# A change to a kernel

A Trainium2 kernel in raw Bass. Each change is traced through the code before it is run; then its result is given, and at the end why.

## The inputs

The reference program's inputs, by name, type and shape:

~~~text
L0_attn_x: float32 [16, 512, 256]
L0_attn_Wq: float32 [512, 256]
L0_attn_Wkv_down: float32 [64, 256]
L0_attn_Wk_up: float32 [512, 64]
L0_attn_Wv_up: float32 [512, 64]
L0_attn_Wo: float32 [256, 512]
L0_ffn_w_gate: float32 [704, 256]
L0_ffn_w_up: float32 [704, 256]
L0_ffn_w_down: float32 [256, 704]
~~~

## The kernel

This version passes the check below. Parts that the changes do not touch are left out, as marked.

~~~python
from contextlib import ExitStack
import concourse.bass as bass
from concourse import mybir
ALU = mybir.AluOpType
ACT = mybir.ActivationFunctionType
AX = mybir.AxisListType
F32 = mybir.dt.float32
F32R = mybir.dt.float32r
U32 = mybir.dt.uint32
BF16 = mybir.dt.bfloat16
P = 128
BLOCK = 16
EXPONENT = 0x7F800000
MAGIC = 1.5 * 2.0 ** 22
MAGIC_SQUARE = (2.0 ** 22 / 6) ** 0.5
MAGIC_LEAST = 2.0 ** 24 / 3
LEAST_SCALE = 1e-12
SHRINK = 1.0 + 2.0 ** -22
LN_EPS = 1e-5
SCALE_STEPS = 4
ROUND_STEPS = 3
class At:
    def __init__(self, c, k=0, i=None):
        self.c, self.k, self.i = c, k, i
    def plus(self, d):
        return At(self.c + d, self.k, self.i)
    def over(self, n):
        return At(self.c // n, self.k // n, self.i)
    def times(self, n, d=0):
        return At(self.c * n + d, self.k * n, self.i)
    def value(self):
        return self.c if self.i is None else self.i * self.k + self.c
    def n(self, per=1, add=0):
        return self.times(per, add).value()
    def any(self, per=1, add=0):
        return self.i is not None or self.c * per + add > 0
    def within(self, n):
        return self.i is not None or 0 <= self.c < n
def transformer_layer(nc, x, Wq, Wkv_down, Wk_up, Wv_up, Wo, w_gate, w_up, w_down, out):
    B, T, D = x.shape
    R = Wkv_down.shape[0]
    HD = Wq.shape[0]
    DH = 64
    H = HD // DH
    I = w_gate.shape[0]
    PAIRS = H // 2
    QH = 4
    QR = P // 4
    CH = T // P
    KD = D // P
    HALF = I // 2
    IB = [(a, min(P, HALF - a)) for a in range(0, HALF, P)]
    NB = len(IB)
    SLOTS = B * H
    assert R == DH == 64 and H == 2 * CH and T == 512 and KD == 2 and HALF % BLOCK == 0 and NB == 3
    assert B % 2 == 0 and B >= 6
    with ExitStack() as ctx:
        def sb(name, shape, dt=F32):
            return ctx.enter_context(nc.sbuf_tensor(name, shape, dt))
        def sem(name):
            return ctx.enter_context(nc.semaphore(name))
        x_in = sb("x_in", [P, 2, CH, D])
        acc = sb("acc", [P, 2, CH, D])
        xn = sb("xn", [P, 2, D])
        xq = sb("xq", [P, 2, D])
        xt_hi = sb("xt_hi", [P, 2, 2 * KD, T], F32R)
        xt_lo = sb("xt_lo", [P, 2, 2 * KD, T], F32R)
        lat = sb("lat", [P, 2, T], F32R)
        lat1 = sb("lat1", [R + 1, 2, T], F32R)
        lat_tok = sb("lat_tok", [P, 2, CH, R])
        q_hi = sb("q_hi", [P, QH, T], F32R)
        q_lo = sb("q_lo", [R + 1, QH, T], F32R)
        qp_hi = sb("qp_hi", [P, T], F32R)
        qp_lo = sb("qp_lo", [P, T], F32R)
        with nc.sbuf_tensor("weights_in", [P, 3 * CH * T], F32) as stage:
            pflat = stage[:, :]
        probs = sb("probs", [P, 2, CH, T])
        on_hi = sb("on_hi", [P, PAIRS, T], F32R)
# ... lines 79 to 92 left out
        NBH, NBX = HALF // BLOCK, D // BLOCK
# ... lines 94 to 106 left out
        row_max = sb("row_max", [P, 2, CH])
        neg_max = sb("neg_max", [CH, 2, P], F32R)
# ... lines 109 to 115 left out
        NR = -(-I // P)
# ... lines 117 to 126 left out
        wo_w = key_sum[:, :, :]
        o1 += PAIRS * P
        wo_t = pflat[:, o1:o1 + PAIRS * D].rearrange("p (n d) -> p n d", d=D)
        inv_rows = nc.dram_tensor("inv_rows", (2, 4, T // 2), F32).ap()
        def psum(name):
            return ctx.enter_context(nc.psum_tensor(name, [P, 512], F32))
        mx = [psum("mx0"), psum("mx1")]
        st = [psum("st0"), psum("st1")]
        po = psum("po")
        m0, m1, m2 = psum("m0"), psum("m1"), psum("m2")
        x_loaded = [[sem(f"x_loaded{b}{c}") for c in range(CH)] for b in range(2)]
        w_loaded = sem("w_loaded")
        f_loaded = [sem(f"{w}_loaded") for w in ("gate", "up", "down")]
        ones_ready = sem("ones_ready")
        const_ready = sem("const_ready")
        zeroed = sem("zeroed")
# ... lines 143 to 166 left out
        lat_hi_done = sem("lat_hi_done")
        lat_lo_done = sem("lat_lo_done")
# ... lines 169 to 175 left out
        q_lo_placed = [sem(f"q_lo_placed{b}") for b in range(2)]
        mx_psum = sem("mx_psum")
        mx_taken = sem("mx_taken")
        mt_psum = sem("mt_psum")
        neg_done = sem("neg_done")
        neg_placed = [sem(f"neg_placed{b}") for b in range(2)]
# ... lines 182 to 213 left out
        def next_chunk(t):
            n = t.plus(11).over(2)
            return n if t.c % 2 and n.within(B * CH) else None
        def norm_chunk(t):
            return next_chunk(t.plus(3))
        def q_pair(t):
            m = t.plus(3).over(2)
            return m if t.c % 2 and m.within(B * PAIRS) else None
        def lat_seq(t):
            s = t.over(H).plus(1)
            return s if t.c % H == 4 and s.within(B) else None
        def ltok_seq(t):
            s = t.over(H).plus(1)
            return s if t.c % H == 6 and s.within(B) else None
        def weighed_pair(t):
            m = t.plus(-2).over(2)
            return m if t.c % 2 == 0 and m.within(B * PAIRS) else None
        def scaled_pair(t):
            m = t.plus(-3).over(2)
            return m if t.c % 2 and m.within(B * PAIRS) else None
        def split_pair(t):
            return weighed_pair(t.plus(-2))
        def down_chunk(t):
            n = t.plus(-5).over(2)
            return n if t.c % 2 and n.within(B * CH) else None
        def wov_half(t):
            s = t.over(H).plus(-1)
            m = s.times(2, t.c % H - 2)
            return m if t.c % H in (2, 3) and m.within(B * 2) else None
        LEAD = [At(c) for c in range(-14, 0)]
        TAIL = [At(SLOTS + c) for c in range(6)]
        def lead_slots(slot):
            for t in LEAD:
                slot(t)
        def all_slots(eng, slot):
            for c in range(SLOTS):
                slot(At(c))
            for t in TAIL:
                slot(t)
        def early_jobs():
            yield ("lat", None, P, KD * P, wl_hi[:, :, :].rearrange("p k c -> p (k c)"),
                   wl_lo[:, :, :].rearrange("p k c -> p (k c)"), 1.0)
            for k in range(KD):
                yield ("qk", k, P, H * R, wqk_hi[:, k, :], wqk_lo[:, k, :], DH ** -0.5)
            for m in range(0, PAIRS, 2):
                yield ("wo_t", m, P, 2 * D, wo_t[:, m:m + 2, :].rearrange("p a d -> p (a d)"), None, 1.0)
            for m in range(0, PAIRS, 2):
                yield ("ov", m, P, 2 * D, wov_hi[:, m:m + 2, :].rearrange("p a d -> p (a d)"),
                       wov_lo[:, m:m + 2, :].rearrange("p a d -> p (a d)"), 1.0)
        def late_jobs():
            for w, off in ((gate_w, 0), (up_w, I)):
                for n in range(0, NR, 4):
                    for k in range(KD):
                        rows = min(4 * P, I - n * P)
                        a = off + n * P
                        yield ("gu", (w, k, n, rows), P, rows, wgu_hi[:, k, a:a + rows], wgu_lo[:, k, a:a + rows], 1.0)
            for j in range(2):
                for n, (a, w) in enumerate(IB):
                    yield ("down", (j * HALF + a, w), w, D, wd_hi[0:w, j, n, :], wd_lo[0:w, j, n, :], 0.5)
        spare = aflat[:, (NR + 1) * D:(NR + 1) * D + 8 * NBH].rearrange("p (r k b) -> p r k b", r=2, k=4)
        w_small = [h_small[:, 0, :, :], h_small[:, 1, :, :], spare[:, 0, :, :], spare[:, 1, :, :]]
        def w_set(n):
            return h_norm if n % 2 == 0 else on[:, :]
        EARLY = list(early_jobs())
        JOBS = EARLY + list(late_jobs())
        WBANKS = [st[0], st[1], po, m0]
        LOWS = [sum(job[5] is not None for job in JOBS[:n]) for n in range(len(JOBS) + 1)]
        def lead_work(t):
            i = t.c + 12
            if i < 0:
                return range(0), range(0)
            quants = (min(2 * i, len(WQUANT)), min(2 * i + 2, len(WQUANT)))
            last = [0] * 7 + [len(EARLY)] + [len(EARLY) + 8] * 2 + [len(JOBS)] * 2
            return range(*quants), range(last[i - 1] if i else 0, last[i])
        WQUANT = []
# ... lines 289 to 294 left out
        def _(sp):
            def load_x(s, c):
                if s.c >= 2:
                    sp.wait_ge(xn_done, s.plus(-2).n(CH, c + 1))
                sp.dma_start(x_in[:, s.c % 2, c, :], x[s.value(), c * P:(c + 1) * P, :]).then_inc(x_loaded[s.c % 2][c], 16)
            load_x(At(0), 0)
            full = (I // P) * P
            for n, (dst, src) in enumerate(((gate_w, w_gate), (up_w, w_up))):
                sp.dma_start(dst[:, 0:I // P, :], src[0:full, :].rearrange("(n p) d -> p n d", p=P)).then_inc(f_loaded[n], 16)
                sp.dma_start(dst[0:I - full, I // P, :], src[full:I, :]).then_inc(f_loaded[n], 16)
            for c in range(1, CH):
                load_x(At(0), c)
            sp.dma_start(wq_w, Wq.rearrange("(n p) d -> p n d", p=P)).then_inc(w_loaded, 16)
            sp.dma_start(wo_w, Wo.rearrange("(n p) e -> p n e", p=P)).then_inc(w_loaded, 16)
            for u in range(2):
                sp.dma_start(latw[u * R:(u + 1) * R, :], Wkv_down).then_inc(w_loaded, 16)
            sp.wait_ge(zeroed, 1)
            for u in range(2):
                for dst, src in ((wk_bd, Wk_up), (wv_bd, Wv_up)):
                    sp.dma_start(dst[u * DH:(u + 1) * DH, :, u * R:(u + 1) * R],
                                 src.rearrange("(n u p) r -> u p n r", u=2, p=DH)[u]).then_inc(w_loaded, 16)
            sp.dma_start(down_w, w_down.rearrange("(n p) i -> p n i", p=P)).then_inc(f_loaded[2], 16)
            def place_query(m, u):
                h = 2 * m.c % QH + u
                sp.wait_ge(q_hi_done, m.n(1, 1))
                if u and m.over(2).any():
                    sp.wait_ge(st_psum, m.n(2 * CH, -2 * CH))
                for v in range(2):
                    sp.dma_start(q_hi[v * R:(v + 1) * R, h, :].bitcast(F32), qp_hi[u * R:(u + 1) * R, :].bitcast(F32)).then_inc(q_hi_placed[u], 16)
                sp.wait_ge(q_lo_done, m.n(1, 1))
                sp.dma_start(q_lo[0:R, h, :].bitcast(F32), qp_lo[u * R:(u + 1) * R, :].bitcast(F32)).then_inc(q_lo_placed[u], 16)
            def slot(t):
                m = scaled_pair(t)
                if m is not None:
                    sp.wait_ge(inv_done, m.n(1, 1))
                    sp.dma_start(inv_rows[m.c % 2], inv_den[0:P:QR, m.c % 2, :]).then_inc(inv_stored, 16)
                u = t.plus(1)
                if u.within(SLOTS):
                    sp.wait_ge(neg_done, u.n(1, 1))
                    sp.dma_start(q_lo[R:R + 1, u.c % QH, :].bitcast(F32), neg_max[:, u.c % 2, :].bitcast(F32)).then_inc(neg_placed[u.c % 2], 16)
                if m is not None:
                    sp.wait_ge(inv_stored, m.n(16, 16))
                    for v in range(2):
                        sp.dma_start(inv_b[v * R:(v + 1) * R, :],
                                     inv_rows[m.c % 2, 2 * v:2 * v + 2, :].rearrange("k q -> (k q)").unsqueeze(0).broadcast_to([R, T])).then_inc(inv_spread, 16)
                m = wov_half(t.plus(-1))
                if m is not None:
                    s, j = m.over(2), m.c % 2
                    if t.i is None:
                        sp.wait_ge(out_done, m.n(1, 1))
                    sp.dma_start(out[s.value(), j * 2 * P:(j + 1) * 2 * P, :].rearrange("(c p) d -> p c d", p=P),
                                 acc[:, s.c % 2, 2 * j:2 * j + 2, :]).then_inc(out_stored[s.c % 2][j], 16)
                m = q_pair(t)
                if m is not None:
                    place_query(m, 0)
                d = t.over(2)
                if t.c % 2 == 0 and d.within(B * CH):
                    s, c = d.over(CH), d.c % CH
                    if d.c == 0:
                        sp.wait_ge(w_psum, len(JOBS))
                        sp.wait_ge(wq_done, len(WQUANT))
                    if s.c >= 2:
                        sp.wait_ge(out_stored[s.c % 2][c // 2], s.over(2).n(16))
                    sp.dma_start(acc[:, s.c % 2, c, :], x[s.value(), c * P:(c + 1) * P, :]).then_inc(res_loaded[c], 16)
                n = t.plus(19).over(2)
                if t.c % 2 and CH <= n.c < B * CH:
                    load_x(n.over(CH), n.c % CH)
                if m is not None:
                    place_query(m, 1)
            lead_slots(slot)
            all_slots(sp, slot)
            for b in range(2):
                for j in range(2):
                    sp.wait_ge(out_stored[b][j], 16 * B // 2)
        @block.gpsimd
        def _(pool):
# ... lines 371 to 376 left out
            def blocks(ap):
                return ap.rearrange("p (b e) -> p b e", e=BLOCK)
            def times_blocks(dst, src, per_block):
                rows, cols = src.shape
                return pool.tensor_tensor(blocks(dst), blocks(src),
                                          per_block.unsqueeze(2).broadcast_to([rows, cols // BLOCK, BLOCK]), ALU.mult)
            def weight_norm(q):
                w, rows, cols = WQUANT[q]
                if q >= 2:
                    pool.wait_ge(wq_done, q - 1)
                pool.wait_ge(w_scales, SCALE_STEPS * (q + 1))
                times_blocks(w_set(q)[0:rows, 0:cols], w[0:rows, :], w_small[q % 4][0:rows, 3, 0:cols // BLOCK]).then_inc(w_norm_done, 1)
            def weights(t, half):
                for q in lead_work(t)[0][half:half + 1]:
                    w, rows, cols = WQUANT[q]
                    if q == 0:
                        weight_norm(0)
                    if q + 1 < len(WQUANT):
                        weight_norm(q + 1)
                    ratio = w_set(q)[0:rows, 0:cols]
                    pool.wait_ge(w_round, q + 1)
                    pool.tensor_tensor(ratio, ratio, w_magic[0:rows, q % 2, 0:cols], ALU.subtract).then_inc(w_grid, 1)
                    pool.wait_ge(w_grid, q + 1)
                    times_blocks(w[0:rows, :], ratio, w_small[q % 4][0:rows, 1, 0:cols // BLOCK]).then_inc(wq_done, 1)
            def add_keys(t, kc):
                total, last = key_sum[:, t.c % 2, :], probs[:, t.c % 2, kc, :]
                pool.wait_ge(exp_done, t.n(CH, kc + 1))
                if kc == 1:
                    if t.over(2).any():
                        pool.wait_ge(den_psum, t.over(2).n())
                    first = probs[:, t.c % 2, 0, :]
                else:
                    pool.wait_ge(sum_step, t.n(CH - 1, kc - 1))
                    first = total
                pool.tensor_tensor(total, first, last, ALU.add).then_inc(sum_step, 1)
            def slot(t):
                w = t.plus(-1)
                if w.within(SLOTS):
                    add_keys(w, 3)
                m = split_pair(t)
                if m is not None:
                    pool.wait_ge(on_hi_done, m.n(1, 1))
                    pool.tensor_tensor(on_lo[:, m.c % PAIRS, :], on[:, :], on_hi[:, m.c % PAIRS, :].bitcast(F32),
                                       ALU.subtract).then_inc(on_lo_done, 1)
                if w.within(SLOTS):
                    pool.wait_ge(h_magic_done, w.n(1, 1))
                    if w.any(1, -1):
                        pool.wait_ge(ht_psum, w.n(1, -1))
                    pool.tensor_tensor(h_norm[:, :], h_norm[:, :], h_magic[:, :], ALU.add).then_inc(h_round, 1)
                    pool.wait_ge(h_round, w.n(1, 1))
                    pool.tensor_tensor(h_norm[:, :], h_norm[:, :], h_magic[:, :], ALU.subtract).then_inc(h_grid, 1)
                    pool.wait_ge(h_grid, w.n(1, 1))
                    times_blocks(hq[:, w.c % 2, 0:HALF], h_norm[:, :], h_small[:, w.c % 2, 1, :]).then_inc(hq_done, 1)
                n = norm_chunk(w)
                if n is not None:
                    pool.wait_ge(x_magic_done, n.n(1, 1))
                    if n.any(1, -1):
                        pool.wait_ge(xt_psum, n.n(1, -1))
                    pool.tensor_tensor(x_norm[:, :], x_norm[:, :], x_magic[:, :], ALU.add).then_inc(x_round, 1)
                    pool.wait_ge(x_round, n.n(1, 1))
                    pool.tensor_tensor(x_norm[:, :], x_norm[:, :], x_magic[:, :], ALU.subtract).then_inc(x_grid, 1)
                    pool.wait_ge(x_grid, n.n(1, 1))
                    times_blocks(xq[:, n.c % 2, :], x_norm[:, :], x_small[:, n.c % 2, 1, :]).then_inc(xq_done, 1)
                n = norm_chunk(t)
                if n is not None:
                    pool.wait_ge(stats_step, n.n(4, 4))
                    pool.tensor_tensor(rstd[:, n.c % 2, 1:2], rstd[:, n.c % 2, 0:1], minus_half[:, :],
                                       ALU.pow).then_inc(rstd_step, 1)
                if t.i is None and t.c < 0:
                    weights(t, 0)
                if t.within(SLOTS):
                    if t.any():
                        pool.wait_ge(hq_done, t.n())
                    pool.wait_ge(h_scales, t.n(SCALE_STEPS, SCALE_STEPS))
                    times_blocks(h_norm[:, :], hid[:, t.c % 2, :], h_small[:, t.c % 2, 3, :]).then_inc(h_norm_done, 1)
                if n is not None:
                    if n.any():
                        pool.wait_ge(xq_done, n.n())
                    pool.wait_ge(x_scales, n.n(SCALE_STEPS, SCALE_STEPS))
                    times_blocks(x_norm[:, :], xn[:, n.c % 2, :], x_small[:, n.c % 2, 3, :]).then_inc(x_norm_done, 1)
                if t.i is None and t.c < 0:
                    weights(t, 1)
                if t.within(SLOTS):
                    add_keys(t, 1)
                    add_keys(t, 2)
# ... lines 462 to 464 left out
        def _(act):
            def jobs(numbers):
                for n in numbers:
                    _, _, rows, cols, hi, _, factor = JOBS[n]
                    act.wait_ge(w_psum, n + 1)
                    act.activation(hi, WBANKS[n % 4][0:rows, 0:cols], ACT.Copy, scale=factor).then_inc(w_hi_done, 1)
            def weights(t, half):
                for q in lead_work(t)[0][half:half + 1]:
                    w, rows, cols = WQUANT[q]
                    square = hid[0:rows, q % 2, 0:cols]
                    act.wait_ge(w_norm_done, q + 1)
                    act.activation(square, w_set(q)[0:rows, 0:cols], ACT.Square, scale=MAGIC_SQUARE).then_inc(w_square, 1)
                    act.wait_ge(w_square, q + 1)
                    if q >= 2:
                        act.wait_ge(w_grid, q - 1)
                    act.activation(w_magic[0:rows, q % 2, 0:cols], square, ACT.Copy, bias=MAGIC_LEAST).then_inc(w_magic_done, 1)
            def slot(t):
                def exp(kc):
                    if t.within(SLOTS):
                        act.wait_ge(st_psum, t.n(CH, kc + 1))
                        if t.over(2).any(CH, kc + 1 - CH):
                            act.wait_ge(pv_done, t.over(2).n(CH, kc + 1 - CH))
                        if kc == 0 and t.any(CH - 1, 1 - CH):
                            act.wait_ge(sum_step, t.n(CH - 1, 1 - CH))
                        act.activation(probs[:, t.c % 2, kc, :], st[kc % 2][:, :], ACT.Exp).then_inc(exp_done, 1)
                if t.within(SLOTS):
                    act.wait_ge(gate_psum, t.n(1, 1))
                    if t.any(1, -1):
                        act.wait_ge(h_norm_done, t.n(1, -1))
                    act.activation(hid[:, t.c % 2, :], m1[:, 0:HALF], ACT.Tanh, scale=0.5).then_inc(tanh_done, 1)
                u = t.plus(1)
                if u.within(SLOTS):
                    act.wait_ge(mt_psum, u.n(1, 1))
                    if u.over(2).any(16):
                        act.wait_ge(neg_placed[u.c % 2], u.over(2).n(16))
                    act.activation(neg_max[:, u.c % 2, :], m2[0:CH, NB * P:(NB + 1) * P], ACT.Copy, scale=-1.0).then_inc(neg_done, 1)
                u = t.plus(-2)
                if u.within(SLOTS):
                    act.wait_ge(ht_psum, u.n(1, 1))
                    act.activation(ht_hi[:, u.c % 4, :, :], m2[:, 0:NB * P].rearrange("p (k q) -> p k q", k=NB),
                                   ACT.Copy).then_inc(ht_hi_done, 1)
                w = t.plus(-1)
                if w.within(SLOTS):
                    act.wait_ge(h_norm_done, w.n(1, 1))
                    act.activation(hid[:, w.c % 2, :], h_norm[:, :], ACT.Square, scale=MAGIC_SQUARE).then_inc(h_square, 1)
                    act.wait_ge(h_square, w.n(1, 1))
                    act.activation(h_magic[:, :], hid[:, w.c % 2, :], ACT.Copy, bias=MAGIC_LEAST).then_inc(h_magic_done, 1)
                n = norm_chunk(w)
                if n is not None:
                    act.wait_ge(x_norm_done, n.n(1, 1))
                    act.activation(xq[:, n.c % 2, :], x_norm[:, :], ACT.Square, scale=MAGIC_SQUARE).then_inc(x_square, 1)
                    act.wait_ge(x_square, n.n(1, 1))
                    act.activation(x_magic[:, :], xq[:, n.c % 2, :], ACT.Copy, bias=MAGIC_LEAST).then_inc(x_magic_done, 1)
                m = split_pair(t)
                if m is not None:
                    act.wait_ge(on_done, m.n(1, 1))
                    if m.over(PAIRS).any(2):
                        act.wait_ge(wov_psum, m.over(PAIRS).n(2))
                    act.activation(on_hi[:, m.c % PAIRS, :], on[:, :], ACT.Copy).then_inc(on_hi_done, 1)
                exp(0)
                m = q_pair(t)
                if m is not None:
                    act.wait_ge(q_psum, m.n(1, 1))
                    if m.any(1, -1):
                        for u in range(2):
                            act.wait_ge(q_hi_placed[u], m.n(2 * 16))
                    act.activation(qp_hi[:, :], m1[:, :], ACT.Copy).then_inc(q_hi_done, 1)
                exp(1)
                exp(2)
                exp(3)
                s = lat_seq(t)
                if s is not None:
                    act.wait_ge(lat_psum, s.n(1, 1))
                    act.activation(lat[:, s.c % 2, :], m1[:, :], ACT.Copy).then_inc(lat_hi_done, 1)
                    act.activation(lat1[0:R, s.c % 2, :], m1[0:R, :], ACT.Copy).then_inc(lat_hi_done, 1)
                n = next_chunk(t)
                if n is not None:
                    c, b = n.c % CH, n.over(CH).c % 2
                    act.wait_ge(xt_psum, n.n(1, 1))
                    act.activation(xt_hi[:, b, :, c * P:(c + 1) * P], m2[:, :].rearrange("p (k q) -> p k q", k=2 * KD),
                                   ACT.Copy).then_inc(xt_hi_done, 1)
                s = ltok_seq(t)
                if s is not None:
                    act.wait_ge(ltok_psum, s.n(1, 1))
                    act.activation(lat_tok[:, s.c % 2, :, 0:R], m1[:, :].rearrange("p (c r) -> p c r", c=CH)[:, :, 0:R],
                                   ACT.Copy).then_inc(ltok_part, 1)
            for t in LEAD:
                weights(t, 0)
# ... lines 553 to 557 left out
        def _(dve):
            def scales(src, small, step, done):
                rows, cols = src.shape
                b = src.rearrange("p (b e) -> p b e", e=BLOCK)
                least = 2 * LEAST_SCALE if step is h_scales else LEAST_SCALE
                dve.tensor_reduce(small[:, 0, :], b, AX.X, ALU.max, apply_absolute_value=True).then_inc(step, 1)
                dve.wait_ge(step, done.n(SCALE_STEPS, 1))
                dve.tensor_scalar(small[:, 2, :], small[:, 0, :], SHRINK / 6.0, SHRINK * least, ALU.mult, ALU.max).then_inc(step, 1)
                dve.tensor_scalar(small[:, 1, :], small[:, 0, :], 1.0 / 6.0, least, ALU.mult, ALU.max).then_inc(step, 1)
                dve.wait_ge(step, done.n(SCALE_STEPS, 2))
                dve.reciprocal(small[:, 3, :], small[:, 2, :]).then_inc(step, 1)
            def to_grid(a, e, step, done):
                dve.tensor_scalar(e.bitcast(U32), a.bitcast(U32), EXPONENT, None, ALU.bitwise_and).then_inc(step, 1)
                dve.wait_ge(step, done.n(ROUND_STEPS, 1))
                dve.tensor_scalar(e, e, 1.0, MAGIC, ALU.max, ALU.mult).then_inc(step, 1)
                dve.wait_ge(step, done.n(ROUND_STEPS, 2))
                dve.tensor_tensor(a, a, e, ALU.add).then_inc(step, 1)
            def jobs(numbers):
                for n in numbers:
                    _, _, rows, cols, hi, lo, factor = JOBS[n]
                    if lo is not None:
                        dve.wait_ge(w_hi_done, n + 1)
                        dve.scalar_tensor_tensor(lo, WBANKS[n % 4][0:rows, 0:cols], factor, hi.bitcast(F32),
                                                 ALU.mult, ALU.subtract).then_inc(w_lo_done, 1)
            def max_rows(t, qc):
                u = t.plus(2)
                if u.within(SLOTS):
                    dve.wait_ge(mx_psum, u.n(CH, qc + 1))
                    dve.tensor_reduce(row_max[:, u.c % 2, qc:qc + 1], mx[qc % 2][:, :], AX.X, ALU.max).then_inc(mx_taken, 1)
            def weight_scales(q):
                w, rows, cols = WQUANT[q]
                if q in (0, NR, 2 * NR):
                    dve.wait_ge(f_loaded[q // NR], 16 * (2 if q < 2 * NR else 1))
                if q >= 4:
                    dve.wait_ge(wq_done, q - 3)
                scales(w[0:rows, :], w_small[q % 4][0:rows, :, 0:cols // BLOCK], w_scales, At(q))
            def weights(t, half):
                for q in lead_work(t)[0][half:half + 1]:
                    w, rows, cols = WQUANT[q]
                    for a in range(q + 2 if q else 0, min(q + 3, len(WQUANT))):
                        weight_scales(a)
                    ratio = w_set(q)[0:rows, 0:cols]
                    dve.wait_ge(w_magic_done, q + 1)
                    dve.tensor_tensor(ratio, ratio, w_magic[0:rows, q % 2, 0:cols], ALU.add).then_inc(w_round, 1)
            def slot(t):
                n = norm_chunk(t)
# ... lines 604 to 610 left out
                    dve.bn_aggr(mean_var[:, b, :], stats[:, b, :]).then_inc(stats_step, 1)
                    dve.wait_ge(stats_step, n.n(4, 3))
                    dve.tensor_tensor(rstd[:, b, 0:1], mean_var[:, b, 1:2], rstd[:, b, 0:1], ALU.add).then_inc(stats_step, 1)
                if t.i is None and t.c < 0:
                    weights(t, 0)
                max_rows(t, 0)
                max_rows(t, 1)
                if t.within(SLOTS):
                    h = hid[:, t.c % 2, :]
                    dve.wait_ge(tanh_done, t.n(1, 1))
                    dve.scalar_tensor_tensor(h, h, 1.0, m1[:, 0:HALF], ALU.add, ALU.mult).then_inc(silu_done, 1)
                if t.within(SLOTS):
                    dve.wait_ge(up_psum, t.n(1, 1))
# ... lines 624 to 636 left out
                if m is not None:
                    dve.wait_ge(q_hi_done, m.n(1, 1))
                    if m.any():
                        for u in range(2):
                            dve.wait_ge(q_lo_placed[u], m.n(16))
                    dve.tensor_tensor(qp_lo[:, :], m1[:, :], qp_hi[:, :].bitcast(F32), ALU.subtract).then_inc(q_lo_done, 1)
                m = weighed_pair(t)
                if m is not None:
# ... lines 645 to 648 left out
                d = down_chunk(t)
                if d is not None:
                    a = acc[:, d.over(CH).c % 2, d.c % CH, :]
                    dve.wait_ge(res_loaded[d.c % CH], d.over(CH).n(16, 16))
                    dve.wait_ge(down_psum, d.n(1, 1))
                    dve.tensor_tensor(a, m0[:, 0:D], a, ALU.add).then_inc(down_taken, 1)
                max_rows(t, 2)
                max_rows(t, 3)
                m = scaled_pair(t)
                if m is not None:
                    dve.wait_ge(inv_spread, m.n(32, 32))
                    dve.wait_ge(pv_done, m.n(CH, CH))
                    if m.any():
                        dve.wait_ge(on_hi_done, m.n())
                        dve.wait_ge(on_lo_done, m.n())
                    dve.tensor_tensor(on[:, :], po[:, :], inv_b[:, :], ALU.mult).then_inc(on_done, 1)
                if n is not None:
# ... lines 666 to 670 left out
                    dve.wait_ge(xn_done, n.n(1, 1))
                    if n.any(1, -1):
                        dve.wait_ge(xq_done, n.n(1, -1))
                    scales(xn[:, b, :], x_small[:, b, :, :], x_scales, n)
                s = lat_seq(t)
                if s is not None:
                    dve.wait_ge(lat_hi_done, s.n(2, 1))
                    low = lat[R:P, s.c % 2, :]
                    dve.tensor_tensor(low, m1[R:P, :], low.bitcast(F32), ALU.subtract).then_inc(lat_lo_done, 1)
                if t.i is None and t.c < 0:
                    weights(t, 1)
                m = next_chunk(t)
                if m is not None:
# ... lines 684 to 694 left out
                s = ltok_seq(t)
                if s is not None:
                    whole = lat_tok[:, s.c % 2, :, 0:R]
                    dve.wait_ge(ltok_part, s.n(1, 1))
                    dve.tensor_tensor(whole, m1[:, :].rearrange("p (c r) -> p c r", c=CH)[:, :, R:P], whole,
                                      ALU.add).then_inc(ltok_done, 1)
            dve.memset(lat1[R:R + 1, :, :].bitcast(F32), 1.0).then_inc(ones_ready, 1)
            dve.memset(hq[:, :, HALF:NB * P], 0.0).then_inc(ones_ready, 1)
            dve.memset(ones[:, :], 1.0).then_inc(ones_ready, 1)
            dve.memset(wd_hi[:, :, NB - 1, :].bitcast(F32), 0.0).then_inc(ones_ready, 1)
            dve.memset(wd_lo[:, :, NB - 1, :].bitcast(F32), 0.0).then_inc(ones_ready, 1)
            for t in LEAD:
                js = lead_work(t)[1]
# ... lines 708 to 711 left out
        def _(pe):
            def limbs(dst, terms):
                ms = [m for lh, ll, rh, rl in terms for m in ((lh, rh), (lh, rl), (ll, rh))]
                for n, (a, b) in enumerate(ms):
                    last = pe.matmul(dst, a, b, start=(n == 0), stop=(n == len(ms) - 1))
                return last
            QUANTS = {}
# ... lines 719 to 724 left out
            def jobs(numbers):
                for n in numbers:
                    kind, index = JOBS[n][:2]
                    bank = WBANKS[n % 4]
                    if n == 0:
                        pe.wait_ge(const_ready, 3)
                        pe.wait_ge(w_loaded, 16 * 8)
                    if n in QUANTS:
                        pe.wait_ge(wq_done, QUANTS[n])
                    if n >= 4:
                        pe.wait_ge(w_hi_done, n - 3)
                        pe.wait_ge(w_lo_done, LOWS[n - 3])
                    if kind == "gu":
                        w, k, a, rows = index
                        for r in range(0, rows, P):
                            m = min(P, rows - r)
                            last = pe.transpose(bank[:, r:r + m], w[0:m, a + r // P, k * P:(k + 1) * P], ident[0:m, 0:m])
                    elif kind == "down":
                        a, w = index
                        for k in range(KD):
                            last = pe.transpose(bank[0:w, k * P:(k + 1) * P], down_w[:, k, a:a + w], ident[:, :])
                    elif kind == "lat":
                        for k in range(KD):
                            last = pe.transpose(bank[:, k * P:(k + 1) * P], latw[:, k * P:(k + 1) * P], ident[:, :])
                    elif kind == "qk":
                        for m in range(PAIRS):
                            last = pe.matmul(bank[:, m * P:(m + 1) * P], wq_w[:, m, index * P:(index + 1) * P],
                                             wk_bd[:, m, :], start=True, stop=True)
                    elif kind == "wo_t":
                        for m in range(2):
                            for k in range(KD):
                                last = pe.transpose(bank[:, m * D + k * P:m * D + (k + 1) * P],
                                                    wo_w[:, k, (index + m) * P:(index + m + 1) * P], ident[:, :])
                    else:
                        pe.wait_ge(w_hi_done, n - 1)
                        for m in range(2):
                            last = pe.matmul(bank[:, m * D:(m + 1) * D], wv_bd[:, index + m, :], wo_t[:, index + m, :],
                                             start=True, stop=True)
                    last.then_inc(w_psum, 1)
            def m0_free(t):
                if wov_half(t) is not None:
                    pe.wait_ge(out_done, wov_half(t).n(1, 1))
                elif down_chunk(t) is not None:
                    pe.wait_ge(down_taken, down_chunk(t).n(1, 1))
                elif t.within(SLOTS):
                    pe.wait_ge(hid_done, t.n(1, 1))
            def m1_free(t):
                if q_pair(t) is not None:
                    pe.wait_ge(q_lo_done, q_pair(t).n(1, 1))
                elif ltok_seq(t) is not None:
                    pe.wait_ge(ltok_done, ltok_seq(t).n(1, 1))
                elif lat_seq(t) is not None:
                    pe.wait_ge(lat_hi_done, lat_seq(t).n(2, 2))
                    pe.wait_ge(lat_lo_done, lat_seq(t).n(1, 1))
                elif t.within(SLOTS):
                    pe.wait_ge(silu_done, t.n(1, 1))
            def turned_taken(t):
                if t.plus(1).within(SLOTS):
                    pe.wait_ge(neg_done, t.n(1, 2))
                if t.plus(-2).within(SLOTS):
                    pe.wait_ge(ht_lo_done, t.n(1, -1))
            def m2_free(t):
                if next_chunk(t) is not None:
                    pe.wait_ge(xt_lo_done, next_chunk(t).n(1, 1))
                elif weighed_pair(t) is not None:
                    pe.wait_ge(inv_done, weighed_pair(t).n(1, 1))
                else:
                    turned_taken(t)
            def query_scores(t, qc):
                u = t.plus(2)
                if u.within(SLOTS):
                    s, m = u.over(H), u.over(2)
                    if qc == 0:
                        pe.wait_ge(q_hi_placed[u.c % 2], m.n(2 * 16, 2 * 16))
                        pe.wait_ge(lat_hi_done, s.n(2, 2))
                        pe.wait_ge(lat_lo_done, s.n(1, 1))
                    if u.any(CH, qc - 1):
                        pe.wait_ge(mx_taken, u.n(CH, qc - 1))
                    pe.matmul(mx[qc % 2][:, :], q_hi[:, u.c % QH, qc * P:(qc + 1) * P], lat[:, s.c % 2, :],
                              start=True, stop=True).then_inc(mx_psum, 1)
            def turn(t):
                u, w = t.plus(-2), t.plus(1)
                if u.within(SLOTS) or w.within(SLOTS):
                    m2_free(t.plus(-1))
                if u.within(SLOTS):
                    pe.wait_ge(hq_done, u.n(1, 1))
                    for k in range(NB):
                        last = pe.transpose(m2[:, k * P:(k + 1) * P], hq[:, u.c % 2, k * P:(k + 1) * P], ident[:, :])
                    last.then_inc(ht_psum, 1)
                if w.within(SLOTS):
                    pe.wait_ge(mx_taken, w.n(CH, CH))
                    pe.transpose(m2[0:CH, NB * P:(NB + 1) * P], row_max[:, w.c % 2, :], ident[:, :]).then_inc(mt_psum, 1)
            def key_scores(t, kc):
                if t.within(SLOTS):
                    s, h = t.over(H), t.c % QH
                    if kc == 0:
                        pe.wait_ge(q_lo_placed[t.c % 2], t.over(2).n(16, 16))
                        pe.wait_ge(neg_placed[t.c % 2], t.over(2).n(16, 16))
                    if t.any(CH, kc - 1):
                        pe.wait_ge(exp_done, t.n(CH, kc - 1))
                    keys = slice(kc * P, (kc + 1) * P)
                    pe.matmul(st[kc % 2][:, :], lat[:, s.c % 2, keys], q_hi[:, h, :], start=True, stop=False)
                    pe.matmul(st[kc % 2][:, :], lat1[:, s.c % 2, keys], q_lo[:, h, :], start=False, stop=True).then_inc(st_psum, 1)
            def into_hidden(t, dst, first, done):
                s, c, j = t.over(H), t.c % H // 2, t.c % 2
                b, tok, cols = s.c % 2, slice(c * P, (c + 1) * P), slice(first + j * HALF, first + (j + 1) * HALF)
                limbs(dst[:, 0:HALF], [(xt_hi[:, b, KD + k, tok], xt_lo[:, b, KD + k, tok], wgu_hi[:, k, cols],
                                        wgu_lo[:, k, cols]) for k in range(KD)]).then_inc(done, 1)
            def gate(t):
                if t.within(SLOTS):
                    m1_free(t.plus(-1))
                    into_hidden(t, m1, 0, gate_psum)
            def up(t):
                if t.within(SLOTS):
                    m0_free(t.plus(-1))
                    into_hidden(t, m0, I, up_psum)
# ... lines 841 to 853 left out
            def weights_sum(t):
                m = weighed_pair(t)
                if m is not None:
                    if t.plus(-2).within(SLOTS) or t.plus(1).within(SLOTS):
                        turned_taken(t)
                    else:
                        m2_free(t.plus(-1))
                    pe.wait_ge(sum_step, m.n(2 * (CH - 1), 2 * (CH - 1)))
                    for k in range(4):
                        last = pe.matmul(m2[k * QR:(k + 1) * QR, 0:T // 2], ones[:, :],
                                         key_sum[:, k // 2, k % 2 * T // 2:(k % 2 + 1) * T // 2], start=True, stop=True)
                    last.then_inc(den_psum, 1)
            def slot(t):
                query_scores(t, 0)
                query_scores(t, 1)
                if lat_seq(t.plus(-1)) is None and ltok_seq(t.plus(-1)) is None:
                    gate(t)
                    up(t)
                else:
                    up(t)
                    gate(t)
# ... lines 875 to 891 left out
                if d is not None:
                    if t.within(SLOTS):
                        pe.wait_ge(hid_done, t.n(1, 1))
                    else:
                        m0_free(t.plus(-1))
                        m0_free(t.plus(-2))
                    pe.wait_ge(ht_lo_done, d.n(2, 2))
                    limbs(m0[:, 0:D], [(ht_hi[:, u.c % 4, k, :], ht_lo[:, u.c % 4, k, :], wd_hi[:, j, k, :], wd_lo[:, j, k, :])
                                       for j, u in enumerate((d.times(2), d.times(2, 1))) for k in range(NB)]).then_inc(down_psum, 1)
                query_scores(t, 2)
                query_scores(t, 3)
                key_scores(t, 2)
                key_scores(t, 3)
                s = lat_seq(t)
                if s is not None or ltok_seq(t) is not None:
                    if t.within(SLOTS):
                        pe.wait_ge(silu_done, t.n(1, 1))
# ... lines 909 to 917 left out
                if s is not None:
                    pe.wait_ge(lat_lo_done, s.n(1, 1))
                    for c in range(CH):
                        last = pe.transpose(m1[:, c * P:(c + 1) * P], lat[:, s.c % 2, c * P:(c + 1) * P].bitcast(F32), ident[:, :])
# ... lines 922 to 938 left out
                if m is not None:
# ... lines 940 to 948 left out
                    for c in range(2):
                        tok = slice((2 * (m.c % 2) + c) * P, (2 * (m.c % 2) + c + 1) * P)
                        last = limbs(m0[:, c * D:(c + 1) * D], [(on_hi[:, p, tok], on_lo[:, p, tok], wov_hi[:, p, :], wov_lo[:, p, :])
                                                                for p in range(PAIRS)])
                    last.then_inc(wov_psum, 1)
            pe.wait_ge(const_ready, 3)
            for t in LEAD:
                jobs(lead_work(t)[1])
                if t.c == -4:
                    pe.wait_ge(ones_ready, 5)
                slot(t)
            pe.wait_ge(w_hi_done, len(JOBS))
            pe.wait_ge(w_lo_done, LOWS[-1])
            all_slots(pe, slot)
_INS = ['L0_attn_x', 'L0_attn_Wq', 'L0_attn_Wkv_down', 'L0_attn_Wk_up', 'L0_attn_Wv_up', 'L0_attn_Wo',
        'L0_ffn_w_gate', 'L0_ffn_w_up', 'L0_ffn_w_down']
def kernel(**inputs):
# ... lines 966 to 971 left out
    for name in _INS:
        a = _np.ascontiguousarray(inputs[name])
        arrays[f"in_{name}_dram"] = a
        args.append(nc.dram_tensor(f"in_{name}_dram", a.shape, _mybir.dt.from_np(a.dtype), kind="ExternalInput").ap())
    shape = inputs['L0_attn_x'].shape
    out = nc.dram_tensor("out_dram", shape, _mybir.dt.float32, kind="ExternalOutput").ap()
# ... lines 978 to 980 left out
~~~

## The check

Each version is built for the chip and then run in the instruction-level simulator with its race detector on. The run must end, and the outputs must be finite and agree with the reference within bounds. A version can fail by a data race, a semaphore race, a deadlock, NaN or inf, wrong values, a read of memory that it has not written, or a refusal by the build. The simulator fills memory that was never written with NaN and refuses most reads of bytes that still belong to an earlier tile.

## Change 1, to the kernel above

~~~diff
--- before.py
+++ after.py
@@ -66,10 +66,10 @@
         xt_hi = sb("xt_hi", [P, 2, 2 * KD, T], F32R)
         xt_lo = sb("xt_lo", [P, 2, 2 * KD, T], F32R)
         lat = sb("lat", [P, 2, T], F32R)
-        lat1 = sb("lat1", [R + 1, 2, T], F32R)
+        lat1 = sb("lat1", [P, 2, T], F32R)
         lat_tok = sb("lat_tok", [P, 2, CH, R])
         q_hi = sb("q_hi", [P, QH, T], F32R)
-        q_lo = sb("q_lo", [R + 1, QH, T], F32R)
+        q_lo = sb("q_lo", [P, QH, T], F32R)
         qp_hi = sb("qp_hi", [P, T], F32R)
         qp_lo = sb("qp_lo", [P, T], F32R)
         with nc.sbuf_tensor("weights_in", [P, 3 * CH * T], F32) as stage:
@@ -130,7 +130,7 @@
         inv_rows = nc.dram_tensor("inv_rows", (2, 4, T // 2), F32).ap()
         def psum(name):
             return ctx.enter_context(nc.psum_tensor(name, [P, 512], F32))
-        mx = [psum("mx0"), psum("mx1")]
+        mx = ctx.enter_context(nc.psum_tensor("mx", [P, 2, 512], F32))
         st = [psum("st0"), psum("st1")]
         po = psum("po")
         m0, m1, m2 = psum("m0"), psum("m1"), psum("m2")
@@ -322,7 +322,7 @@
                 for v in range(2):
                     sp.dma_start(q_hi[v * R:(v + 1) * R, h, :].bitcast(F32), qp_hi[u * R:(u + 1) * R, :].bitcast(F32)).then_inc(q_hi_placed[u], 16)
                 sp.wait_ge(q_lo_done, m.n(1, 1))
-                sp.dma_start(q_lo[0:R, h, :].bitcast(F32), qp_lo[u * R:(u + 1) * R, :].bitcast(F32)).then_inc(q_lo_placed[u], 16)
+                sp.dma_start(q_lo[R:P, h, :].bitcast(F32), qp_lo[u * R:(u + 1) * R, :].bitcast(F32)).then_inc(q_lo_placed[u], 16)
             def slot(t):
                 m = scaled_pair(t)
                 if m is not None:
@@ -331,7 +331,9 @@
                 u = t.plus(1)
                 if u.within(SLOTS):
                     sp.wait_ge(neg_done, u.n(1, 1))
-                    sp.dma_start(q_lo[R:R + 1, u.c % QH, :].bitcast(F32), neg_max[:, u.c % 2, :].bitcast(F32)).then_inc(neg_placed[u.c % 2], 16)
+                    if u.c == 0:
+                        sp.wait_ge(ones_ready, 7)
+                    sp.dma_start(q_lo[0:1, u.c % QH, :].bitcast(F32), neg_max[:, u.c % 2, :].bitcast(F32)).then_inc(neg_placed[u.c % 2], 16)
                 if m is not None:
                     sp.wait_ge(inv_stored, m.n(16, 16))
                     for v in range(2):
@@ -536,7 +538,7 @@
                 if s is not None:
                     act.wait_ge(lat_psum, s.n(1, 1))
                     act.activation(lat[:, s.c % 2, :], m1[:, :], ACT.Copy).then_inc(lat_hi_done, 1)
-                    act.activation(lat1[0:R, s.c % 2, :], m1[0:R, :], ACT.Copy).then_inc(lat_hi_done, 1)
+                    act.activation(lat1[R:P, s.c % 2, :], m1[R:P, :], ACT.Copy).then_inc(lat_hi_done, 1)
                 n = next_chunk(t)
                 if n is not None:
                     c, b = n.c % CH, n.over(CH).c % 2
@@ -579,11 +581,11 @@
                         dve.wait_ge(w_hi_done, n + 1)
                         dve.scalar_tensor_tensor(lo, WBANKS[n % 4][0:rows, 0:cols], factor, hi.bitcast(F32),
                                                  ALU.mult, ALU.subtract).then_inc(w_lo_done, 1)
-            def max_rows(t, qc):
+            def max_rows(t, half):
                 u = t.plus(2)
                 if u.within(SLOTS):
-                    dve.wait_ge(mx_psum, u.n(CH, qc + 1))
-                    dve.tensor_reduce(row_max[:, u.c % 2, qc:qc + 1], mx[qc % 2][:, :], AX.X, ALU.max).then_inc(mx_taken, 1)
+                    dve.wait_ge(mx_psum, u.n(CH, 2 * half + 2))
+                    dve.tensor_reduce(row_max[:, u.c % 2, 2 * half:2 * half + 2], mx[:, :, :], AX.X, ALU.max).then_inc(mx_taken, 1)
             def weight_scales(q):
                 w, rows, cols = WQUANT[q]
                 if q in (0, NR, 2 * NR):
@@ -614,7 +616,6 @@
                 if t.i is None and t.c < 0:
                     weights(t, 0)
                 max_rows(t, 0)
-                max_rows(t, 1)
                 if t.within(SLOTS):
                     h = hid[:, t.c % 2, :]
                     dve.wait_ge(tanh_done, t.n(1, 1))
@@ -652,8 +653,7 @@
                     dve.wait_ge(res_loaded[d.c % CH], d.over(CH).n(16, 16))
                     dve.wait_ge(down_psum, d.n(1, 1))
                     dve.tensor_tensor(a, m0[:, 0:D], a, ALU.add).then_inc(down_taken, 1)
-                max_rows(t, 2)
-                max_rows(t, 3)
+                max_rows(t, 1)
                 m = scaled_pair(t)
                 if m is not None:
                     dve.wait_ge(inv_spread, m.n(32, 32))
@@ -674,7 +674,7 @@
                     scales(xn[:, b, :], x_small[:, b, :, :], x_scales, n)
                 s = lat_seq(t)
                 if s is not None:
-                    dve.wait_ge(lat_hi_done, s.n(2, 1))
+                    dve.wait_ge(lat_hi_done, s.n(2, 2))
                     low = lat[R:P, s.c % 2, :]
                     dve.tensor_tensor(low, m1[R:P, :], low.bitcast(F32), ALU.subtract).then_inc(lat_lo_done, 1)
                 if t.i is None and t.c < 0:
@@ -698,7 +698,10 @@
                     dve.wait_ge(ltok_part, s.n(1, 1))
                     dve.tensor_tensor(whole, m1[:, :].rearrange("p (c r) -> p c r", c=CH)[:, :, R:P], whole,
                                       ALU.add).then_inc(ltok_done, 1)
-            dve.memset(lat1[R:R + 1, :, :].bitcast(F32), 1.0).then_inc(ones_ready, 1)
+            dve.memset(lat1[0:R, :, :].bitcast(F32), 0.0).then_inc(ones_ready, 1)
+            dve.memset(q_lo[0:R, :, :].bitcast(F32), 0.0).then_inc(ones_ready, 1)
+            dve.wait_ge(ones_ready, 2)
+            dve.memset(lat1[0:1, :, :].bitcast(F32), 1.0).then_inc(ones_ready, 1)
             dve.memset(hq[:, :, HALF:NB * P], 0.0).then_inc(ones_ready, 1)
             dve.memset(ones[:, :], 1.0).then_inc(ones_ready, 1)
             dve.memset(wd_hi[:, :, NB - 1, :].bitcast(F32), 0.0).then_inc(ones_ready, 1)
@@ -790,18 +793,19 @@
                     pe.wait_ge(inv_done, weighed_pair(t).n(1, 1))
                 else:
                     turned_taken(t)
-            def query_scores(t, qc):
+            def query_scores(t, half):
                 u = t.plus(2)
                 if u.within(SLOTS):
-                    s, m = u.over(H), u.over(2)
-                    if qc == 0:
+                    s, m, h = u.over(H), u.over(2), u.c % QH
+                    if half == 0:
                         pe.wait_ge(q_hi_placed[u.c % 2], m.n(2 * 16, 2 * 16))
                         pe.wait_ge(lat_hi_done, s.n(2, 2))
-                        pe.wait_ge(lat_lo_done, s.n(1, 1))
-                    if u.any(CH, qc - 1):
-                        pe.wait_ge(mx_taken, u.n(CH, qc - 1))
-                    pe.matmul(mx[qc % 2][:, :], q_hi[:, u.c % QH, qc * P:(qc + 1) * P], lat[:, s.c % 2, :],
-                              start=True, stop=True).then_inc(mx_psum, 1)
+                    if u.any(2, half):
+                        pe.wait_ge(mx_taken, u.n(2, half))
+                    for v, keys in enumerate((lat, lat1)):
+                        rows, qc = slice(v * R, (v + 1) * R), 2 * half + v
+                        pe.matmul(mx[:, v, :], q_hi[rows, h, qc * P:(qc + 1) * P], keys[rows, s.c % 2, :],
+                                  start=True, stop=True).then_inc(mx_psum, 1)
             def turn(t):
                 u, w = t.plus(-2), t.plus(1)
                 if u.within(SLOTS) or w.within(SLOTS):
@@ -812,12 +816,13 @@
                         last = pe.transpose(m2[:, k * P:(k + 1) * P], hq[:, u.c % 2, k * P:(k + 1) * P], ident[:, :])
                     last.then_inc(ht_psum, 1)
                 if w.within(SLOTS):
-                    pe.wait_ge(mx_taken, w.n(CH, CH))
+                    pe.wait_ge(mx_taken, w.n(2, 2))
                     pe.transpose(m2[0:CH, NB * P:(NB + 1) * P], row_max[:, w.c % 2, :], ident[:, :]).then_inc(mt_psum, 1)
             def key_scores(t, kc):
                 if t.within(SLOTS):
                     s, h = t.over(H), t.c % QH
                     if kc == 0:
+                        pe.wait_ge(lat_lo_done, s.n(1, 1))
                         pe.wait_ge(q_lo_placed[t.c % 2], t.over(2).n(16, 16))
                         pe.wait_ge(neg_placed[t.c % 2], t.over(2).n(16, 16))
                     if t.any(CH, kc - 1):
@@ -865,7 +870,6 @@
                     last.then_inc(den_psum, 1)
             def slot(t):
                 query_scores(t, 0)
-                query_scores(t, 1)
                 if lat_seq(t.plus(-1)) is None and ltok_seq(t.plus(-1)) is None:
                     gate(t)
                     up(t)
@@ -898,8 +902,7 @@
                     pe.wait_ge(ht_lo_done, d.n(2, 2))
                     limbs(m0[:, 0:D], [(ht_hi[:, u.c % 4, k, :], ht_lo[:, u.c % 4, k, :], wd_hi[:, j, k, :], wd_lo[:, j, k, :])
                                        for j, u in enumerate((d.times(2), d.times(2, 1))) for k in range(NB)]).then_inc(down_psum, 1)
-                query_scores(t, 2)
-                query_scores(t, 3)
+                query_scores(t, 1)
                 key_scores(t, 2)
                 key_scores(t, 3)
                 s = lat_seq(t)
@@ -955,7 +958,7 @@
             for t in LEAD:
                 jobs(lead_work(t)[1])
                 if t.c == -4:
-                    pe.wait_ge(ones_ready, 5)
+                    pe.wait_ge(ones_ready, 7)
                 slot(t)
             pe.wait_ge(w_hi_done, len(JOBS))
             pe.wait_ge(w_lo_done, LOWS[-1])
~~~

### Trace

1. The hunks in order, without judgement.
   - `lat1` and `q_lo` grow from 65 partitions to 128.
   - `mx` becomes one PSUM tensor `[P, 2, 512]` in place of two banks.
   - The low query is placed in `q_lo[R:P]`. The negative maximum goes to `q_lo[0:1]`, after a new SP wait `ones_ready, 7`.
   - ACT copies `m1[R:P]` into `lat1[R:P]`.
   - `max_rows` takes a half: one reduce over both banks, one `mx_taken` per half, and two calls per slot instead of four.
   - The DVE subtraction into `lat[R:P]` waits for `lat_hi_done` 2s+2 instead of 2s+1.
   - DVE memsets: zeros into `lat1[0:R]` and `q_lo[0:R]`, a wait, then ones into `lat1[0:1]`.
   - `query_scores` takes a half and issues two matmuls of 64 rows. Its `lat_lo_done` wait moves to `key_scores`.
   - `turn` waits for `mx_taken` 2w+2. PE waits for `ones_ready` 7 at slot -4.

2. Space. A `[65, N]` tensor already reserves its bytes on every partition, so the two taller SBUF tensors shift no offsets. PSUM was 2+2+1+3 = 8 banks. The new `mx` is 2·512·4 = 4096 bytes per partition, two banks, so the total is still 8. Each `mx[:, v, :]` is 2048 bytes, one bank per matmul if the tensor starts on a bank, which it does as the first of these allocations among whole-bank tensors.

3. Does the new layout give the same key scores? `lat` holds the rounded latent in rows 0..63 and, after the DVE subtraction, the remainder in rows 64..127. `latw` is loaded twice (`for u in range(2)`), so `m1[R:P]` repeats `m1[0:R]`, and `lat1[R:P]` therefore holds the high latent. `q_lo[R:P]` holds the low query on the same rows. Row 0 pairs ones with `neg_max`, and rows 1..63 pair zero with zero. The second matmul gives hi·q_lo − max, as before. The operands were 65 rows and are now 128, all on matching partitions.

4. Who writes the new rows before PE reads them? The memsets cover `lat1[0:R, :, :]`, both buffers, and `q_lo[0:R, :, :]`, all four heads. The increments on `ones_ready` are zeros, zeros, ones, `hq`, `ones`, `wd_hi`, `wd_lo`: seven. PE waits for 7 at t=-4; its first `key_scores` is t=0. The old constant 5 was for five memsets, so 7 agrees with the two added. Rows 64..127 come from ACT (`lat_hi_done`) and from SP (`q_lo_placed`), and both waits precede the read. No row is left as NaN.

5. Can a memset overwrite a later value? `lat1[0:1]` overlaps the zero memset on the same engine. The Trainium skill says that DVE program order alone does not make a dependent pair safe; `dve.wait_ge(ones_ready, 2)` stands between them, and only those two increments come first. The DMA to `q_lo[0:1]` first runs at t=-1 with u.c=0, exactly where `sp.wait_ge(ones_ready, 7)` is placed; later heads follow that wait on SP. The earlier DMAs to `q_lo[R:P]` touch other partitions. The memsets run before DVE's lead slots and wait on nothing but themselves, so SP cannot be held for ever.

6. ACT and DVE on bank `m1`. The second ACT copy used to read quadrants 0 and 1 while DVE read 2 and 3. Now both read `m1[R:P]`, the same quadrants, which the Trainium skill's PSUM page makes a collision even for two reads. Is it ordered? The new wait is `lat_hi_done` 2s+2: for s=0 it is 2, after both copies; for s=1 it is 4. The collision is excluded. ACT and DVE both use 64 partitions from partition 64, input and output alike.

7. The query maxima: operands. For v=0: `q_hi[0:64]` with `lat[0:64]`. For v=1: `q_hi[64:128]`, the copy made by the second DMA in `place_query`, with `lat1[64:128]`. Both pairs start on equal partitions, 0 and 64. Query chunks are 2·half+v = 0,1,2,3, written to the columns `2*half:2*half+2` in the same order, since the reduce over X of `[P,2,512]` gives `[P,2]`. Does dropping the low latent matter? The maximum is subtracted as row 0 of every score and cancels in the division by the key sum; a slightly rounded maximum only shifts the exponent. Values stay correct.

8. Two row tiles could run together. The Trainium skill says that different row tiles must not write one PSUM bank at the same time. v=0 writes bank 0 of `mx` and v=1 bank 1, so the pair is apart. The next half rewrites bank 0 only after `mx_taken`. The skill states that matmuls complete in program order, so `mx_psum` rises in order too.

9. `mx` counts, with CH=4.
   - u=0: half 0 has `u.any(2, 0)` false and no wait; `mx_psum` reaches 2; DVE waits for 2, reduces, `mx_taken`=1. Half 1 waits for 1; `mx_psum` reaches 4; DVE waits for 4, `mx_taken`=2.
   - u=1: half 0 waits for 2, half 1 for 3; DVE waits for 6 and 8.
   - u=9: PE waits for 18 and 19; DVE for 38 and 40.
   - Last head SLOTS-1: PE waits for 2·SLOTS-2 and 2·SLOTS-1; DVE for 4·SLOTS-2 and 4·SLOTS.
   Both banks are always drained before being overwritten.

10. Does the coarser handshake close a cycle? PE at the start of slot t waits for DVE's `max_rows(t-1, 1)`. The old qc=1 call there already waited for 4u, the last reduce of slot t-1. The only work moved behind it is PE's first matmul, on which nothing of DVE's slot t-1 depends: that reduce needs only matmuls that PE issued in slot t-1. PE's half 1 needs `max_rows(t, 0)`, which stands before DVE's tanh wait, and its two matmuls are issued at the head of PE's slot. No cycle appears. Part of PE's slot is left out, but the calls shown keep the old positions.

11. `turn` and `row_max`. For w, 2w+2 means both halves of head w, as 4w+4 did. DVE rewrites `row_max[:, u%2]` after `mx_psum` of head u; PE issued the transpose of head u-2 at slot u-3, before the scores of head u at slot u-2, so that read is complete.

12. The moved `lat_lo_done` wait. Query scores now read only `lat[0:R]` and `lat1[R:P]`; `lat_hi_done` 2s+2 covers both. DVE may write `lat[R:P]` meanwhile, on other partitions. The full `lat` is read in `key_scores`, where kc=0 waits for s+1; for s=0 the writer is slot -4 and the reader slot 0. The token transposes keep their own wait.

13. Reuse of buffers. `lat1[R:P]` for sequence s is written in slot 8(s-1)+4. Sequence s-2's last query scores were at slot 8(s-1)-3 and its last key scores at 8(s-1)-1. ACT's `lat_psum` wait follows those in PE order. For `q_lo`, the head is the same slot as before and the SP waits that guard its reuse are unchanged, and growing the rows adds no reader outside `key_scores`.

14. Weighing. No fault has been found. The riskiest access is ACT's and DVE's shared read of `m1[R:P]`, closed by `dve.wait_ge(lat_hi_done, s.n(2, 2))`; next is the two-bank reduce, closed by `pe.wait_ge(mx_taken, u.n(2, half))`. What remains open is only how the builder treats 64-row fp32r matmuls starting at partition 64; the Trainium skill lists row tiles at such starts and states no bar against them. The forecast is a pass.

Verdict before the run: it passes the check (chance of passing: 88 in 100).

### Result

The version passed the check. It also gave the right result on a Trainium2 chip.

## Why change 1 passed

A near version failed with a data race:

~~~text
PsumBankConflict: PSUM bank conflict (core 0): DVE READ(m1) and the earlier Activation READ(m1) both use PSUM bank 6, partitions 64-95, and nothing orders them: the earlier instruction is Activation instruction #63 and engine DVE is only synchronized with Activation instructions through #62.
Prior Instruction I-5234 : ACT Activation out=[dt.float32r@lat1_set+65536:[[1024, 64], [1, 512]]] in=[dt.float32@m1_set+32768:[[512, 64], [1, 512]], 0, 1, 0] func=ActivationFunctionType.Copy  update:S[lat_hi_done]++1
[cut]
~~~

From that version to this one:

~~~diff
--- before.py
+++ after.py
@@ -675,5 +675,5 @@
                 s = lat_seq(t)
                 if s is not None:
-                    dve.wait_ge(lat_hi_done, s.n(2, 1))
+                    dve.wait_ge(lat_hi_done, s.n(2, 2))
                     low = lat[R:P, s.c % 2, :]
                     dve.tensor_tensor(low, m1[R:P, :], low.bitcast(F32), ALU.subtract).then_inc(lat_lo_done, 1)
@@ -823,4 +823,5 @@
                     s, h = t.over(H), t.c % QH
                     if kc == 0:
+                        pe.wait_ge(lat_lo_done, s.n(1, 1))
                         pe.wait_ge(q_lo_placed[t.c % 2], t.over(2).n(16, 16))
                         pe.wait_ge(neg_placed[t.c % 2], t.over(2).n(16, 16))
~~~

The change moves ACT's second copy from `m1[0:R, :]` to `m1[R:P, :]`, the partitions that DVE reads in `dve.tensor_tensor(low, m1[R:P, :], ...)`. In the kernel before the change the second copy stayed on partitions 0 to 63 and DVE on 64 to 127, so waiting for the first copy alone, `s.n(2, 1)`, was enough: the skill's PSUM page lets different quadrants of a bank be accessed at once, and makes two engines on the same bank and quadrant a collision even when both only read.

Now the line that keeps it right is `dve.wait_ge(lat_hi_done, s.n(2, 2))`, which asks for both ACT increments of sequence s: 2 for s=0, 4 for s=1.

The near version kept `s.n(2, 1)`. It also lacked the `lat_lo_done` wait in `key_scores`, but that is a wait of PE and orders nothing between this ACT copy and DVE's read. Its message names an ACT Copy of 64 partitions out to `lat1_set+65536` from `m1_set`, updating `lat_hi_done`: the second copy. It is instruction #63, while DVE was synchronized only through #62, likely the first copy. The conflict is in bank 6, partitions 64-95. The message does not print the DVE instruction; the `low` subtraction is the likely one.

The trace in hindsight. Step 6 decided it: it found that ACT and DVE now read the same quadrants of `m1`, and closed this with 2s+2, which is 2 for s=0 and 4 for s=1. The counts in steps 4, 9 and 12 recount correctly: seven `ones_ready` increments, DVE waits of 38 and 40 at u=9, slot -4 as writer for s=0. Step 13 leans on the `lat_psum` increment, whose line is left out. The doubt left open in step 14, the 64-row matmuls from partition 64, is settled: the build and simulator accepted them, and the chip run gave the right result.

To carry over. When a copy is moved to other partitions of a PSUM bank, recheck which quadrants every other engine reads there, and whether its wait counts that copy's own increment; two reads in one bank and quadrant also need an order.
